# A change to a kernel

A Trainium2 kernel in raw Bass. Each change is traced through the code before it is run; then its result is given, and at the end why.

## The inputs

From the reference program:

~~~python
kernel_name = 'mk_metaformer_d2_conv_nhwc128_r2_41f5a6'
~~~

The reference program's inputs, by name, type and shape:

~~~text
x: float32 [1, 256, 256, 64]
L0_conv_mask: float32 [1, 256, 256]
L0_conv_ln_in_w: float32 [64]
L0_conv_ln_in_b: float32 [64]
L0_conv_w_ap: float32 [64, 64]
L0_conv_b_ap: float32 [64]
L0_conv_w_ag: float32 [64, 64]
L0_conv_b_ag: float32 [64]
L0_conv_w_bp: float32 [64, 64]
L0_conv_b_bp: float32 [64]
L0_conv_w_bg: float32 [64, 64]
L0_conv_b_bg: float32 [64]
L0_conv_ln_out_w: float32 [64]
L0_conv_ln_out_b: float32 [64]
L0_conv_w_z: float32 [64, 64]
L0_conv_b_z: float32 [64]
L0_conv_w_g: float32 [64, 64]
L0_conv_b_g: float32 [64]
L0_ffn_W: float32 [64, 64]
L0_ffn_V: float32 [64, 64]
L0_ffn_gamma: float32 [64]
L0_ffn_beta: float32 [64]
L1_conv_mask: float32 [1, 256, 256]
L1_conv_w_ap: float32 [64, 64]
L1_conv_b_ap: float32 [64]
L1_conv_w_ag: float32 [64, 64]
L1_conv_b_ag: float32 [64]
L1_conv_w_bp: float32 [64, 64]
L1_conv_b_bp: float32 [64]
L1_conv_w_bg: float32 [64, 64]
L1_conv_b_bg: float32 [64]
L1_conv_w_g: float32 [64, 64]
L1_conv_b_g: float32 [64]
L1_conv_w_z: float32 [64, 64]
L1_conv_b_z: float32 [64]
L1_conv_ln_in_w: float32 [64]
L1_conv_ln_in_b: float32 [64]
L1_conv_ln_out_w: float32 [64]
L1_conv_ln_out_b: float32 [64]
L1_ffn_router_w: float32 [64, 8]
L1_ffn_router_b: float32 [8]
L1_ffn_expert_w: float32 [8, 64, 64]
L1_ffn_expert_b: float32 [8, 64]
~~~

## The kernel

This version passes the check below. Parts that the changes do not touch are left out, as marked.

~~~python
from contextlib import ExitStack
import numpy as np
import concourse.bass as bass
from concourse import mybir
F32 = mybir.dt.float32
BF16 = mybir.dt.bfloat16
I32 = mybir.dt.int32
ALU = mybir.AluOpType
ACT = mybir.ActivationFunctionType
AX = mybir.AxisListType
P = 128
N = 256
C = 64
H = 2
R = 4
G = N // R
BLK = 32
NB = N // BLK
RB = NB // H
CH = 2
E = 8
class Scope(ExitStack):
# ... lines 23 to 25 left out
    def sb(self, name, shape, dt=F32):
        return self.enter_context(self.nc.sbuf_tensor(f"{self.tag}_{name}", shape, dt))
    def ps(self, name, shape=(P, 512), dt=F32):
        return self.enter_context(self.nc.psum_tensor(f"{self.tag}_{name}", list(shape), dt))
    def sem(self, name):
        self.sems.append(self.nc.alloc_semaphore(f"{self.tag}_{name}"))
        return self.sems[-1]
# ... lines 33 to 37 left out
def over(ap, n):
    return ap.unsqueeze(len(ap.shape)).to_broadcast(list(ap.shape) + [n])
def constants(nc, ident, ones3, numbers):
    with Scope(nc, "cst") as m:
        made, rows_made = m.sem("made"), m.sem("rows_made")
# ... lines 43 to 80 left out
def prepare_weights(nc, tag, weight, bias3, blocks, gain, offset, ident):
    width = len(blocks) * H * C
    with Scope(nc, tag) as m:
# ... lines 84 to 89 left out
        zeroed, loaded, rows, summed, step = (m.sem(n) for n in ("zeroed", "loaded", "rows", "summed", "step"))
        n_loads = len(blocks) * H * 4 + 2 * H
        cuts = [(at, min(at + 512, width)) for at in range(0, width, 512)]
        with nc.Block() as block:
            @block.sync
            def _(sp):
                sp.wait_ge(zeroed, 3)
                for k, (matrix, bias) in enumerate(blocks):
                    for h in range(H):
                        at = (k * H + h) * C
# ... lines 100 to 113 left out
            def _(dve):
# ... lines 115 to 127 left out
                dve.tensor_scalar(weight[:], weight[:], gain_col[:], None, ALU.mult).then_inc(step, 1)
                at = 3
                dve.wait_ge(step, at)
                for q in range(3):
                    dve.tensor_copy(part[q][:], bias_rows[:]).then_inc(step, 1)
                    at += 1
                    dve.wait_ge(step, at)
                    if q < 2:
                        dve.tensor_tensor(bias_rows[:], bias_rows[:], part[q][:], ALU.subtract).then_inc(step, 1)
                        at += 1
                        dve.wait_ge(step, at)
# ... lines 139 to 146 left out
def layer_norm(m, tiles, kind, numbers):
# ... lines 148 to 151 left out
    counted, var_made, known, seen = (m.sem(n) for n in ("ln_counted", "ln_var_made", "ln_known", "ln_seen"))
    def find_variances(dve, n, q, tokens):
# ... lines 154 to 157 left out
        dve.sem_inc(seen, 1)
# ... lines 159 to 162 left out
        dve.tensor_scalar(var[q][:], moments[:, :, 1], *kind, ALU.mult, ALU.add).then_inc(var_made, 1)
    def find_scales(pool, n, q):
        pool.wait_ge(var_made, n + 1)
        pool.tensor_tensor(rstd[q][:], var[q][:], numbers[:, 0:1].to_broadcast([P, tiles]), ALU.pow).then_inc(known, 1)
    return find_variances, find_scales, rstd, known
def quads(eng, unit):
    with eng.Fori(0, G // 4 - 1) as t:
        for j in range(4):
            unit(t * 4 + j, t, j, 3)
    for j in range(4):
        unit(G - 4 + j, G // 4 - 1, j, 3 - j)
def quads_peeled(eng, unit):
    for j in range(4):
        unit(j, 0, j, 3, j > 0)
    with eng.Fori(1, G // 4 - 1) as t:
        for j in range(4):
            unit(t * 4 + j, t, j, 3, True)
    for j in range(4):
# ... lines 181 to 186 stand in the diff
        prepare_weights(nc, tag + "p", weight, bias3,
                        [(w["w_ag"], w["b_ag"]), (w["w_bg"], w["b_bg"]), (w["w_ap"], w["b_ap"]),
                         (w["w_bp"], w["b_bp"]), (w["w_g"], w["b_g"])], w["ln_in_w"], w["ln_in_b"],
                        ident)
        mask_sb = m.sb("mask", [P, H, N])
        b_stage = m.sb("b_stage", [P, 2, H, C // CH, BLK, CH])
        xs = [m.sb(f"x{q}", [P, H, R, C]) for q in range(4)]
        xn = [m.sb(f"xn{q}", [P, R, H, C]) for q in range(2)]
        zt = [m.sb(f"zt{q}", [P, R * P]) for q in range(2)]
        sig = m.sb("sig", [P, R, 4 * C])
        prod = m.sb("prod", [P, R, 2, H, C])
        gs = [m.sb(f"gs{q}", [P, H, R, C]) for q in range(2)]
        find_variances, find_scales, rstd, known = layer_norm(m, H * R, DOUBLE, numbers)
        tp = [m.ps(f"tp{q}") for q in range(2)]
        pg = [m.ps(f"pg{q}") for q in range(2)]
        pv = [m.ps(f"pv{i}") for i in range(R)]
        mask_in = m.sem("mask_in")
        x_in = [m.sem(f"x_in{q}") for q in range(4)]
        xn_made, xt_made, zt_made = m.sem("xn_made"), m.sem("xt_made"), m.sem("zt_made")
        v_made, sig_made, prod_made, g_made, gs_made = (
            m.sem(n) for n in ("v_made", "sig_made", "prod_made", "g_made", "gs_made"))
        gs_stored = [m.sem(f"gs_stored{q}") for q in range(2)]
        a_made, b_made = m.sem("a_made"), m.sem("b_made")
        b_stored = [m.sem(f"b_stored{q}") for q in range(2)]
        with nc.Block() as block:
            @block.sync
            def _(sp):
# ... lines 214 to 249 stand in the diff
                dve.sem_inc(a_made, 1)
                dve.sem_inc(b_made, 1)
                def measure(n, t, j):
                    dve.wait_ge(x_in[j], 16 * (t + 1))
                    find_variances(dve, n, j % 2, [xs[j][:, h, i, :] for h in range(H) for i in range(R)])
                def rescale(n, j):
                    dve.wait_ge(known, n + 1)
                    dve.tensor_tensor(xn[j % 2][:].rearrange("p i h c -> p h i c"), xs[j][:],
                                      over(rstd[j % 2][:].rearrange("p (h i) -> p h i", h=H), C),
                                      ALU.mult).then_inc(xn_made, 1)
                def product(u, i):
                    dve.wait_ge(sig_made, u * R + i + 1)
                    dve.tensor_tensor(prod[:, i].rearrange("p a h c -> p (a h c)"), pv[i][:, 4 * C:8 * C],
                                      sig[:, i, :], ALU.mult).then_inc(prod_made, 1)
# ... lines 264 to 267 left out
                def unit(u, t, j, ahead):
                    if ahead:
                        rescale(u + 1, (j + 1) % 4)
                    for i in range(R):
                        if i == 0:
                            dve.wait_ge(a_made, u + 1)
                        if i == R // 2:
                            dve.wait_ge(b_made, u + 1)
                        product(u, i)
                        if i == 1 and ahead > 2:
                            measure(u + 3, t + (j + 3) // 4, (j + 3) % 4)
                quads(dve, unit)
            @block.gpsimd
            def _(pool):
# ... lines 282 to 285 left out
                def mask_rows(u, part, buf, row):
                    i0, n = part * (R // 2), R // 2
                    pool.wait_ge(prod_made, u * R + R + i0 + n)
                    by = mask_sb[:, :, bass.ds(u * R + i0, n)]
                    pool.tensor_tensor(a_res[:, :, :, bass.ds(u * R + i0, n)].rearrange("p h c i -> p i h c"),
                                       prod[:, i0:i0 + n, 0], over(by.rearrange("p h i -> p i h"), C), ALU.mult)
                    for h in range(H):
                        ins = pool.tensor_tensor(
                            b_stage[:, buf, h, :, bass.ds(row + i0, n), :].rearrange("p n i c -> p i n c"),
                            prod[:, i0:i0 + n, 1, h, :].rearrange("p i (n c) -> p i n c", c=CH),
                            over(over(mask_sb[:, h, bass.ds(u * R + i0, n)], C // CH), CH), ALU.mult)
                    ins.then_inc(b_made if part else a_made, 1)
                def unit(u, j, ahead, buf, row):
                    mask_rows(u, 0, buf, row)
                    if ahead > 2:
                        find_scales(pool, u + 3, (j + 3) % 2)
                    mask_rows(u, 1, buf, row)
# ... lines 303 to 309 stand in the diff
                            unit(blk * (BLK // R) + t * 4 + j, j, 3, blk % 2, (t * 4 + j) * R)
                    if last:
                        for j in range(4):
                            unit(G - 4 + j, j, 3 - j, blk % 2, BLK - 4 * R + j * R)
            @block.tensor
            def _(pe):
                def flip(n, q):
                    pe.wait_ge(xn_made, n + 5)
                    for i in range(R):
                        ins = pe.transpose(tp[q][:, i * P:(i + 1) * P],
                                           xn[q][:, i].rearrange("p h c -> p (h c)"), ident[:])
                    ins.then_inc(xt_made, 1)
# ... lines 322 to 336 left out
                def unit(u, t, j, ahead):
                    for i in range(R):
                        if i == 2 and ahead:
                            flip(u + 1, (j + 1) % 2)
                        project(u, j % 2, i)
                quads(pe, unit)
            @block.scalar
            def _(act):
                act.sem_inc(gs_made, 2)
                act.sem_inc(gs_stored[0], 16)
                act.sem_inc(gs_stored[1], 16)
                def take(n, q):
                    act.wait_ge(xt_made, n + 1)
                    act.activation(zt[q][:], tp[q][:], ACT.Copy).then_inc(zt_made, 1)
                take(0, 0)
                def unit(u, t, j, ahead):
                    q = j % 2
                    for i in range(R):
                        if i == 3 and ahead:
                            take(u + 1, 1 - q)
                        act.wait_ge(v_made, u * R + i + 1)
                        act.activation(sig[:, i, :], pv[i][:, 0:4 * C], ACT.Sigmoid).then_inc(sig_made, 1)
                    act.wait_ge(g_made, u + 1)
                    act.wait_ge(gs_stored[q], (t * 2 + j // 2 + 1) * 16)
                    act.activation(gs[q][:].rearrange("p h i c -> p i h c"),
                                   pg[q][:].rearrange("p (i h c) -> p i h c", i=R, h=H),
                                   ACT.Sigmoid).then_inc(gs_made, 1)
                    act.wait_ge(gs_made, u + 3)
                    act.dma_start(gate_dram[:, :, bass.ds(u * R, R), :], gs[q][:]).then_inc(gs_stored[q], 16)
# ... lines 366 to 368 left out
def conv_combine(nc, tag, x, w, a_res, b_dram, gate_dram, out, ident, ones3, numbers):
    TI = P
    TILES = [(h, ih) for h in range(H) for ih in range(N // TI)]
    STEPS = 16
    SR = TI // STEPS
    SC = C // STEPS
    SUBS = SC // CH
    PAIRS = SR // 2
    ROUNDS = len(TILES) + 1
    last_step = len(TILES) * STEPS - 1
    rows = [t.rearrange("p h i c -> p (h i) c") for t in (x, gate_dram, out)]
    with Scope(nc, tag) as m:
# ... lines 381 to 390 left out
        tp = [m.ps(f"tp{q}") for q in range(2)]
        po = [m.ps(f"po{q}") for q in range(2)]
# ... lines 393 to 396 left out
        pn_made, pt_made, pt_copied, o_made, gated, added, stored = (
# ... lines 398 to 411 left out
        def behind(part, r, t, q, first):
# ... lines 413 to 423 left out
        def slot(n, tile, i=None):
            at = (n - tile * STEPS) * SR
            return bass.ds(at, SR) if i is None else bass.ds(at + i, 1)
        with nc.Block() as block:
# ... lines 428 to 440 left out
            def _(pe):
                pe.sem_inc(pt_made, 1)
                def add_up(r, s, q):
# ... lines 444 to 446 left out
                    for j in range(SUBS):
                        pe.wait_ge(b_in[j], (n + 1) * 16)
                        for c in range(CH):
                            at = (j * CH + c) * TI
# ... lines 451 to 455 left out
                def flip(n, half, q, tile):
                    pe.wait_ge(pn_made, n + 1)
                    for j in range(PAIRS):
                        ins = pe.transpose(tp[q][:, j * P:(j + 1) * P],
                                           pn[:, 2 * j:2 * j + 2, :].rearrange("p i c -> p (i c)"), ident[:])
                    ins.then_inc(pt_made, 1)
# ... lines 462 to 500 left out
            def _(pool):
                def rescaling(n, half, q, tile):
                    find_scales(pool, n, q)
                def add(n, half, q, tile):
                    pool.wait_ge(gated, n + 3)
                    pool.wait_ge(x_in[q], (half + 1) * 16)
                    at = ptile[tile % 2][:, slot(n, tile), :]
# ... lines 508 to 514 left out
            def _(act):
# ... lines 516 to 530 left out
                def store(n, half, q, tile):
                    act.wait_ge(added, n + 1)
                    act.dma_start(rows[2][:, bass.ds(n * SR, SR), :],
                                  ptile[tile % 2][:, slot(n, tile), :]).then_inc(stored, 16)
                    if not isinstance(n, int) or n + 2 <= last_step:
                        fetch_gate(n + 2, q)
# ... lines 537 to 549 left out
def scan_input(nc, tag, x, w_t, gamma, beta, wx, scale, shift, ident, numbers):
    with Scope(nc, tag) as m:
# ... lines 552 to 554 left out
        xs = [m.sb(f"x{q}", [P, H, R, C]) for q in range(4)]
        xn = [m.sb(f"xn{q}", [P, R, H, C]) for q in range(2)]
# ... lines 557 to 562 left out
        tp = [m.ps(f"tp{q}") for q in range(2)]
        po = [m.ps(f"po{q}") for q in range(2)]
# ... lines 565 to 567 left out
        w_in, zeroed, w_made = m.sem("w_in"), m.sem("zeroed"), m.sem("w_made")
        xn_made, xt_made, zt_made, o_made, wx_made, counted = (
            m.sem(n) for n in ("xn_made", "xt_made", "zt_made", "o_made", "wx_made", "counted"))
# ... lines 571 to 586 left out
        with nc.Block() as block:
# ... lines 588 to 596 left out
            def _(dve):
                at = 0
# ... lines 599 to 623 left out
                def unit(u, t, j, ahead):
                    if ahead:
                        rescale(u + 1, (j + 1) % 4)
                    if ahead > 2:
                        measure(u + 3, t + (j + 3) // 4, (j + 3) % 4)
                    count(u)
# ... lines 630 to 650 left out
            def _(pool):
# ... lines 652 to 654 left out
                def unit(u, t, j, ahead):
                    if ahead > 2:
                        find_scales(pool, u + 3, (j + 3) % 2)
# ... lines 658 to 661 left out
            def _(pe):
                def flip(n, q):
                    pe.wait_ge(xn_made, n + 5)
                    for i in range(R):
                        ins = pe.transpose(tp[q][:, i * P:(i + 1) * P], xn[q][:, i].rearrange("p h c -> p (h c)"),
                                           ident[:])
                    ins.then_inc(xt_made, 1)
                flip(0, 0)
                pe.wait_ge(w_in, 16 * 3 * H)
                def unit(u, t, j, ahead):
                    q = j % 2
                    pe.wait_ge(zt_made, u + 1)
                    pe.wait_ge(wx_made, u + 1)
                    pe.matmul(po[q][:], weight[:], zt[q][:], start=True, stop=True).then_inc(o_made, 1)
                    if ahead:
                        flip(u + 1, 1 - q)
# ... lines 678 to 683 left out
            def _(act):
                act.sem_inc(wx_made, 2)
                def take(n, q):
                    act.wait_ge(xt_made, n + 1)
                    act.activation(zt[q][:], tp[q][:], ACT.Copy).then_inc(zt_made, 1)
                take(0, 0)
                def unit(u, t, j, ahead):
                    q = j % 2
                    act.wait_ge(o_made, u + 1)
                    act.activation(wx[:, :, bass.ds(u * R, R)].rearrange("p s i -> p i s"),
                                   po[q][:].rearrange("p (i s) -> p i s", i=R), ACT.Copy).then_inc(wx_made, 1)
                    if ahead:
                        take(u + 1, 1 - q)
                quads(act, unit)
def scan(nc, tag, v_t, wx, scale, shift, y_dram):
    STEPS = 64
# ... lines 700 to 703 left out
    LANES = SH * 2
    CLOSE = 2.0 ** -18
    with Scope(nc, tag) as m:
# ... lines 707 to 715 left out
        pl = [m.ps(f"lane{q}") for q in range(LANES)]
        pc = m.ps("count")
        v_in, zeroed, started, product, summed, y_made, ends_made, check, counted, again_made = (
# ... lines 719 to 721 left out
        CHECKS = 5
# ... lines 723 to 749 left out
        with nc.Block() as block:
# ... lines 751 to 773 left out
            def _(dve):
# ... lines 775 to 800 left out
                def run(sweep):
# ... lines 802 to 806 left out
                    at = sweep * CHECKS
# ... lines 808 to 858 left out
def add_scan(nc, tag, x, y_dram, out, ident):
    GB = BLK // R
    with Scope(nc, tag) as m:
        yb = [m.sb(f"y{q}", [P, P, BLK]) for q in range(2)]
        xs = [m.sb(f"x{q}", [P, H, R, C]) for q in range(4)]
        tp = [m.ps(f"tp{q}") for q in range(2)]
        y_in = [m.sem(f"y_in{q}") for q in range(2)]
        x_in = [m.sem(f"x_in{q}") for q in range(4)]
        stored = [m.sem(f"stored{q}") for q in range(4)]
        flipped, added, y_used = m.sem("flipped"), m.sem("added"), m.sem("y_used")
        with nc.Block() as block:
            @block.sync
            def _(sp):
                with sp.Fori(0, G // 4) as t:
                    for j in range(4):
                        sp.wait_ge(stored[j], (t + 1) * 16)
                        sp.dma_start(xs[j][:], x[:, :, bass.ds((t * 4 + j) * R, R), :]).then_inc(x_in[j], 16)
            @block.gpsimd
            def _(pool):
                pool.sem_inc(y_used, 2)
                with pool.Fori(0, NB // 2) as b2:
                    for buf in range(2):
                        pool.wait_ge(y_used, b2 * 2 + buf + 1)
                        pool.dma_start(yb[buf][:], y_dram[:, bass.ds(b2 * 2 + buf, 1)]
                                      .rearrange("p b s i -> p (b s) i")).then_inc(y_in[buf], 16)
            @block.tensor
            def _(pe):
                with pe.Fori(0, NB // 2) as b2:
                    for buf in range(2):
                        pe.wait_ge(y_in[buf], (b2 + 1) * 16)
                        for g in range(GB):
# ... lines 890 to 894 left out
                            if g == GB - 1:
                                pe.wait_ge(flipped, n + 1)
                                pe.sem_inc(y_used, 1)
            @block.vector
            def _(dve):
                dve.sem_inc(added, 2)
                with dve.Fori(0, G // 4) as t:
                    for j in range(4):
# ... lines 903 to 905 left out
                        at = xs[j][:].rearrange("p h i c -> p i h c")
                        dve.tensor_tensor(at, tp[j % 2][:].rearrange("p (i h c) -> p i h c", i=R, h=H), at,
                                          ALU.add).then_inc(added, 1)
            @block.scalar
            def _(act):
                for j in range(4):
                    act.sem_inc(stored[j], 16)
                with act.Fori(0, G // 4) as t:
                    for j in range(4):
                        n = t * 4 + j
                        act.wait_ge(added, n + 3)
                        act.dma_start(out[:, :, bass.ds(n * R, R), :], xs[j][:]).then_inc(stored[j], 16)
                for j in range(4):
# ... lines 919 to 943 stand in the diff
        second = m.sb("second", [P, T, E])
        work = m.sb("work", [P, T, E])
        top = m.sb("top", [P, 2, T])
        pick = m.sb("pick", [P, T])
        gap = m.sb("gap", [P, T])
        share = m.sb("share", [P, 2, T])
        shares = m.sb("shares", [P, 2, T * E])
        wt = [m.sb(f"wt{q}", [T * E, P]) for q in range(2)]
# ... lines 952 to 986 stand in the diff
                    at += 1
                    dve.wait_ge(made, at)
                    if q < 2:
                        dve.tensor_tensor(router_rows[:], router_rows[:], part[:, q, :], ALU.subtract).then_inc(made, 1)
                        at += 1
                        dve.wait_ge(made, at)
                for q in range(3):
                    ins = dve.tensor_copy(router3[32 * q:32 * q + 32, :], part[32 * q:32 * q + 32, q, :])
# ... lines 995 to 1001 stand in the diff
        stored = [m.sem(f"stored{q}") for q in range(4)]
        xe_used = m.sem("xe_used")
        ROUTE_STEPS = 14
        with nc.Block() as block:
            @block.sync
            def _(sp):
                sp.sem_inc(out_made, 4)
                with sp.Fori(0, G // 4) as t:
                    for j in range(4):
                        n = t * 4 + j
                        sp.wait_ge(out_made, n + 1)
                        sp.dma_start(xs[j][:], x[:, :, bass.ds(n * R, R), :]).then_inc(x_in[j], 16)
            @block.vector
            def _(dve):
                def measure(n, t, j):
                    dve.wait_ge(x_in[j], 16 * (t + 1))
                    find_variances(dve, n, j % 2, [xs[j][:, h, i, :] for h in range(H) for i in range(R)])
                def choose(n, part):
                    base = n * ROUTE_STEPS
                    def after(step):
                        dve.wait_ge(route, base + step)
                    def candidates(largest):
                        return dve.tensor_tensor(work[:], logit[:], over(largest, E), ALU.is_ge)
                    def rank_them():
                        return dve.tensor_tensor(work[:], work[:], rank[:].unsqueeze(1).to_broadcast([P, T, E]),
# ... lines 1027 to 1033 stand in the diff
                        after(2)
                        candidates(top[:, 0, :]).then_inc(route, 1)
                        after(3)
                        rank_them().then_inc(route, 1)
                        after(4)
                        dve.tensor_reduce(pick[:], work[:], AX.X, ALU.max).then_inc(route, 1)
                    if part == 2:
                        after(5)
                        dve.tensor_tensor(first[:], work[:], over(pick[:], E), ALU.is_ge).then_inc(route, 1)
                        after(6)
                        dve.scalar_tensor_tensor(logit[:], first[:], -FAR, logit[:], ALU.mult, ALU.add
                                                 ).then_inc(route, 1)
                        after(7)
                        dve.tensor_reduce(top[:, 1, :], logit[:], AX.X, ALU.max).then_inc(route, 1)
                    if part == 3:
                        after(8)
                        dve.tensor_tensor(gap[:], top[:, 1, :], top[:, 0, :], ALU.subtract).then_inc(gap_made, 1)
                        candidates(top[:, 1, :]).then_inc(route, 1)
                        after(9)
                        rank_them().then_inc(route, 1)
                    if part == 4:
                        after(10)
                        dve.tensor_reduce(pick[:], work[:], AX.X, ALU.max).then_inc(route, 1)
                        after(11)
                        dve.tensor_tensor(second[:], work[:], over(pick[:], E), ALU.is_ge).then_inc(route, 1)
                    if part == 5:
                        after(12)
                        dve.wait_ge(share_made, n + 1)
                        dve.tensor_tensor(first[:], first[:], over(share[:, 0, :], E), ALU.mult).then_inc(route, 1)
                        dve.tensor_tensor(second[:], second[:], over(share[:, 1, :], E), ALU.mult).then_inc(route, 1)
                        after(14)
                        dve.tensor_tensor(shares[:], twofold(first), twofold(second), ALU.add).then_inc(w_made, 1)
                def twofold(t):
# ... lines 1067 to 1089 stand in the diff
                for part in range(6):
                    choose(0, part)
# ... lines 1092 to 1107 stand in the diff
            def _(pool):
                def rescale(n, j):
                    find_scales(pool, n, j % 2)
                    pool.wait_ge(known, n + 1)
                    pool.wait_ge(xt_made, n + 1)
                    pool.tensor_tensor(xn[:].rearrange("p i h c -> p h i c"), xs[j][:],
                                       over(rstd[j % 2][:].rearrange("p (h i) -> p h i", h=H), C),
                                       ALU.mult).then_inc(xn_made, 1)
                rescale(0, 0)
                rescale(1, 1)
                def unit(u, t, j, ahead):
                    if ahead > 1:
                        rescale(u + 2, (j + 2) % 4)
                quads(pool, unit)
            @block.scalar
            def _(act):
                for j in range(4):
# ... lines 1125 to 1136 stand in the diff
                    act.activation(share[:, 1, :], gap[:], ACT.Sigmoid).then_inc(share_made, 1)
# ... lines 1138 to 1154 stand in the diff
            @block.tensor
# ... lines 1156 to 1220 stand in the diff
    def scratch(name, shape):
        return nc.dram_tensor(name, shape, F32, kind="Internal").ap()
    b_dram = scratch("b_scratch", [H, C // CH, P, H, RB, BLK, CH])
    gate_dram = scratch("gate_scratch", [P, H, N, C])
    t0 = scratch("after_conv0", [P, H, N, C])
    y_dram = scratch("scan_scratch", [P, NB, P, BLK])
    t1 = scratch("after_scan", [P, H, N, C])
    t2 = scratch("after_conv1", [P, H, N, C])
    with ExitStack() as s:
        ident = s.enter_context(nc.sbuf_tensor("ident", [P, P], F32))
        ones3 = s.enter_context(nc.sbuf_tensor("ones3", [P, P], BF16))
        numbers = s.enter_context(nc.sbuf_tensor("numbers", [P, 1], F32))
        constants(nc, ident, ones3, numbers)
        for layer, (x, y) in enumerate([(a["x"], t0), (t1, t2)]):
            w = {k: a[f"L{layer}_conv_{k}"] for k in CONV}
            with nc.sbuf_tensor(f"a_res{layer}", [P, H, C, N], F32) as a_res:
# ... lines 1237 to 1239 left out
            if layer == 0:
                with nc.sbuf_tensor("wx", [P, P, N], F32) as wx, nc.sbuf_tensor("bn_scale", [P, 1], F32) as scale, \
                        nc.sbuf_tensor("bn_shift", [P, 1], F32) as shift:
# ... lines 1243 to 1268 left out
~~~

## The check

Each version is built for the chip and then run in the instruction-level simulator with its race detector on. The run must end, and the outputs must be finite and agree with the reference within bounds. A version can fail by a data race, a semaphore race, a deadlock, NaN or inf, wrong values, a read of memory that it has not written, or a refusal by the build. The simulator fills memory that was never written with NaN and refuses most reads of bytes that still belong to an earlier tile.

## Change 1, to the kernel above

~~~diff
--- before.py
+++ after.py
@@ -181,6 +181,9 @@
         unit(G - 4 + j, G // 4 - 1, j, 3 - j, True)
 def conv_project(nc, tag, x, mask, w, a_res, b_dram, gate_dram, ident, ones3, numbers):
     W_COLS = 10 * C
+    PER = BLK // R
+    PIECE = C // CH // PER
+    B_STORED = 16 * H * PER
     with Scope(nc, tag) as m:
         weight = m.sb("weight", [P, W_COLS])
         bias3 = m.sb("bias3", [P, W_COLS], BF16)
@@ -214,36 +217,36 @@
                 sp.dma_start(mask_sb[:], mask).then_inc(mask_in, 16)
                 sp.sem_inc(xn_made, 4)
                 for buf in range(2):
-                    sp.sem_inc(b_stored[buf], 16 * H)
+                    sp.sem_inc(b_stored[buf], B_STORED)
                 def load(n, j):
                     sp.wait_ge(xn_made, n + 1)
                     sp.dma_start(xs[j][:], x[:, :, bass.ds(n * R, R), :]).then_inc(x_in[j], 16)
-                def store_b(row_half, blk, buf, groups):
-                    sp.wait_ge(b_made, groups + 1)
+                def store_b(blk, piece):
+                    chunks = bass.ds(piece * PIECE, PIECE)
                     for k in range(H):
-                        sp.dma_start(b_dram[row_half, :, :, k, bass.ds(blk, 1)].rearrange("n p b i c -> p n (b i c)"),
-                                     b_stage[:, buf, k].rearrange("p n i c -> p n (i c)")).then_inc(b_stored[buf], 16)
+                        sp.dma_start(b_dram[blk // RB, chunks, :, k, blk % RB].rearrange("n p i c -> p n (i c)"),
+                                     b_stage[:, blk % 2, k, chunks].rearrange("p n i c -> p n (i c)")
+                                     ).then_inc(b_stored[blk % 2], 16)
                 AHEAD = 3
-                PER = BLK // R
                 for n in range(AHEAD):
                     load(n, n)
-                for row_half in range(H):
-                    last = row_half == H - 1
-                    with sp.Fori(0, RB // 2 - 1 if last else RB // 2) as b2:
-                        for buf in range(2):
-                            first = row_half * RB * PER + (b2 * 2 + buf) * PER
-                            for g in range(PER):
-                                load(first + g + AHEAD, (g + AHEAD) % 4)
-                            store_b(row_half, b2 * 2 + buf, buf, first + PER)
+                for blk in range(NB):
+                    last = blk == NB - 1
+                    with sp.Fori(0, PER // 4 - 1 if last else PER // 4) as t:
+                        for j in range(4):
+                            load(blk * PER + t * 4 + j + AHEAD, (j + AHEAD) % 4)
+                            if blk > 0:
+                                sp.wait_ge(b_made, blk * PER + 1)
+                                store_b(blk - 1, t * 4 + j)
                     if last:
-                        for buf in range(2):
-                            first = G - (2 - buf) * PER
-                            for g in range(PER):
-                                if first + g + AHEAD < G:
-                                    load(first + g + AHEAD, (g + AHEAD) % 4)
-                            store_b(row_half, RB - 2 + buf, buf, first + PER)
+                        load(G - 1, 3)
+                        for piece in range(PER - 4, PER):
+                            store_b(blk - 1, piece)
+                        sp.wait_ge(b_made, G + 1)
+                        with sp.Fori(0, PER) as piece:
+                            store_b(blk, piece)
                 for buf in range(2):
-                    sp.wait_ge(b_stored[buf], 16 * H * (NB // 2 + 1))
+                    sp.wait_ge(b_stored[buf], B_STORED * (NB // 2 + 1))
             @block.vector
             def _(dve):
                 dve.sem_inc(prod_made, R)
@@ -303,7 +306,7 @@
                 per = BLK // R // 4
                 for blk in range(NB):
                     if blk >= 2:
-                        pool.wait_ge(b_stored[blk % 2], (blk // 2 + 1) * 16 * H)
+                        pool.wait_ge(b_stored[blk % 2], (blk // 2 + 1) * B_STORED)
                     last = blk == NB - 1
                     with pool.Fori(0, per - 1 if last else per) as t:
                         for j in range(4):
@@ -919,25 +922,23 @@
                     act.wait_ge(stored[j], 16 * (G // 4 + 1))
 def experts(nc, tag, x, router_w, router_b, expert_w, expert_b, out, ident, ones3, numbers):
     T = H * R
-    TH = 4
-    PAIRS = E // 2
-    ROUNDS = (T // TH) * PAIRS
     FAR = 1e30
     F16 = mybir.dt.float16
     with Scope(nc, tag) as m:
-        router = m.sb("router", [P, E])
+        router = m.sb("router", [P, H * E])
         router3 = m.sb("router3", [P, E], BF16)
         router_rows = m.sb("router_rows", [P, E])
         part = m.sb("part", [P, 3, E], BF16)
-        expert = m.sb("expert", [P, PAIRS, C])
-        expert_bias = m.sb("expert_bias", [T * E, T, C])
-        spread = m.sb("spread", [P, T, PAIRS, 2, C], F16)
+        expert = m.sb("expert", [P, E, P])
+        expert_bias = m.sb("expert_bias", [T * E, R, P])
+        spread = m.sb("spread", [P, R, E, P], F16)
         twice = m.sb("twice", [P, T * E])
         rank = m.sb("rank", [P, E])
         xs = [m.sb(f"x{q}", [P, H, R, C]) for q in range(4)]
         xn = m.sb("xn", [P, R, H, C])
-        xt = [m.sb(f"xt{q}", [P, T, P]) for q in range(4)]
-        xe = [m.sb(f"xe{q}", [P, TH, P]) for q in range(2)]
+        xt = [m.sb(f"xt{q}", [P, R * P]) for q in range(4)]
+        xe = [m.sb(f"xe{q}", [P, R * P]) for q in range(2)]
+        yt = m.sb("yt", [P, R * P])
         find_variances, find_scales, rstd, known = layer_norm(m, T, PLAIN, numbers)
         logit = m.sb("logit", [P, T, E])
         first = m.sb("first", [P, T, E])
@@ -952,35 +953,42 @@
         wt16 = [m.sb(f"wt16{q}", [P, P], F16) for q in range(2)]
         whole16 = m.sb("whole16", [P, P], F16)
         outs = [m.sb(f"out{q}", [P, H, R, C]) for q in range(4)]
-        tp = [m.ps(f"tp{q}") for q in range(2)]
-        pl = m.ps("logits")
-        pw = m.ps("turned")
+        tp = m.ps("tp")
+        tb = m.ps("tb")
+        pr = m.ps("routing")
+        pl, pw = pr[:, 0:T * E], pr[:, P:2 * P]
         pb = [m.ps(f"spread{q}") for q in range(2)]
         po = [m.ps(f"po{q}") for q in range(2)]
         zeroed, loaded, made = (m.sem(n) for n in ("zeroed", "loaded", "made"))
-        n_loads = 2 + 3 + E + T * E
+        n_loads = H + 3 + H * E + T
         with nc.Block() as block:
             @block.sync
             def _(sp):
-                sp.wait_ge(zeroed, 5)
-                sp.dma_start(router[0:C, :], router_w).then_inc(loaded, 16)
+                sp.wait_ge(zeroed, 6)
+                for h in range(H):
+                    sp.dma_start(router[h * C:(h + 1) * C, h * E:(h + 1) * E], router_w).then_inc(loaded, 16)
                 for q in range(3):
                     sp.dma_start(router_rows[32 * q:32 * q + 1, :], router_b.unsqueeze(0)).then_inc(loaded, 16)
-                for e in range(E):
-                    sp.dma_start(expert[(e % 2) * C:(e % 2 + 1) * C, e // 2, :], expert_w[e]).then_inc(loaded, 16)
-                for t in range(T):
-                    sp.dma_start(expert_bias[t * E:(t + 1) * E, t, :], expert_b).then_inc(loaded, 16)
+                for h in range(H):
+                    for e in range(E):
+                        sp.dma_start(expert[h * C:(h + 1) * C, e, h * C:(h + 1) * C], expert_w[e]).then_inc(loaded, 16)
+                    for i in range(R):
+                        at = (i * H + h) * E
+                        sp.dma_start(expert_bias[at:at + E, i, h * C:(h + 1) * C], expert_b).then_inc(loaded, 16)
             @block.vector
             def _(dve):
-                for t in (router, router_rows, expert_bias, router3):
+                for t in (router, router_rows, expert, expert_bias, router3):
                     dve.memset(t[:], 0.0).then_inc(zeroed, 1)
                 for e in range(E):
                     ins = dve.memset(rank[:, e:e + 1], float(E - e))
                 ins.then_inc(zeroed, 1)
                 dve.tensor_tensor(twice[:], ident[:, 0:C], ident[:, C:2 * C], ALU.add).then_inc(made, 1)
                 dve.wait_ge(made, 1)
-                dve.tensor_copy(spread[:].rearrange("p t a b c -> p (t a b) c"), over(twice[:], C)).then_inc(made, 1)
-                dve.wait_ge(loaded, 16 * (1 + 3 + E + T))
+                by_tile = twice[:].rearrange("p (i h e) -> p i e h", h=H, e=E)
+                for i in range(R):
+                    ins = dve.tensor_copy(spread[:, i].rearrange("p e (h c) -> p e h c", h=H), over(by_tile[:, i], C))
+                ins.then_inc(made, 1)
+                dve.wait_ge(loaded, 16 * n_loads)
                 at = 2
                 for q in range(3):
                     dve.tensor_copy(part[:, q, :], router_rows[:]).then_inc(made, 1)
@@ -995,7 +1003,8 @@
                 ins.then_inc(made, 1)
         center_weights(nc, tag + "c", [router[:], expert[:].rearrange("p a c -> p (a c)")], ident, po)
         x_in = [m.sem(f"x_in{q}") for q in range(4)]
-        xn_made, xt_made, xt_copied, l_made = m.sem("xn_made"), m.sem("xt_made"), m.sem("xt_copied"), m.sem("l_made")
+        xn_made, xt_made, xt_copied, l_made, y_copied, y_turned = (
+            m.sem(n) for n in ("xn_made", "xt_made", "xt_copied", "l_made", "y_copied", "y_turned"))
         gap_made, share_made, w_made, w_turned, w_copied, w_split, spread_made, xe_made, o_made, out_made, route = (
             m.sem(n) for n in ("gap_made", "share_made", "w_made", "w_turned", "w_copied", "w_split", "spread_made",
                                "xe_made", "o_made", "out_made", "route"))
@@ -1027,7 +1036,7 @@
                                                  ALU.mult)
                     if part == 0:
                         dve.wait_ge(l_made, n + 1)
-                        dve.tensor_copy(logit[:].rearrange("p t e -> p (t e)"), pl[:, 0:T * E]).then_inc(route, 1)
+                        dve.tensor_copy(logit[:].rearrange("p t e -> p (t e)"), pl).then_inc(route, 1)
                         after(1)
                         dve.tensor_reduce(top[:, 0, :], logit[:], AX.X, ALU.max).then_inc(route, 1)
                     if part == 1:
@@ -1067,23 +1076,22 @@
                     return t[:].rearrange("p t e -> p (t e)").unsqueeze(1).to_broadcast([P, 2, T * E])
                 def split(n, q):
                     dve.wait_ge(w_turned, n + 1)
-                    dve.tensor_copy(wt[q][:], pw[0:T * E, 0:P])
-                    dve.tensor_copy(whole16[:], pw[:, 0:P]).then_inc(w_split, 1)
+                    dve.tensor_copy(wt[q][:], pw[0:T * E, :])
+                    dve.tensor_copy(whole16[:], pw).then_inc(w_split, 1)
                     dve.wait_ge(w_split, n * 2 + 1)
                     dve.tensor_copy(wt16[q][0:C, :], whole16[0:C, :])
-                    dve.tensor_tensor(wt16[q][C:P, :], pw[C:P, 0:P], whole16[C:P, :], ALU.subtract
+                    dve.tensor_tensor(wt16[q][C:P, :], pw[C:P, :], whole16[C:P, :], ALU.subtract
                                       ).then_inc(w_split, 1)
-                def scale_inputs(u, j, k):
-                    dve.wait_ge(spread_made, u * ROUNDS + k + 1)
-                    dve.wait_ge(xe_used, u * ROUNDS + k + 1)
-                    dve.tensor_tensor(xe[k % 2][:].rearrange("p t s -> p (t s)"), pb[k % 2][:],
-                                      xt[j][:, (k // PAIRS) * TH:(k // PAIRS + 1) * TH, :]
-                                      .rearrange("p t s -> p (t s)"), ALU.mult).then_inc(xe_made, 1)
+                def scale_inputs(u, j, e):
+                    dve.wait_ge(spread_made, u * E + e + 1)
+                    dve.wait_ge(xe_used, u * E + e + 1)
+                    dve.tensor_tensor(xe[e % 2][:], pb[e % 2][:], xt[j][:], ALU.mult).then_inc(xe_made, 1)
                 def finish(n, t, j):
-                    dve.wait_ge(o_made, n + 1)
+                    dve.wait_ge(y_turned, n + 2)
                     dve.wait_ge(stored[j], (t + 1) * 16)
-                    dve.tensor_tensor(outs[j][:].rearrange("p h i c -> p (h i c)"), po[j % 2][:],
-                                      xs[j][:].rearrange("p h i c -> p (h i c)"), ALU.add).then_inc(out_made, 1)
+                    dve.tensor_tensor(outs[j][:].rearrange("p h i c -> p i h c"),
+                                      tb[:].rearrange("p (i h c) -> p i h c", i=R, h=H),
+                                      xs[j][:].rearrange("p h i c -> p i h c"), ALU.add).then_inc(out_made, 1)
                 dve.sem_inc(xe_made, 2)
                 measure(0, 0, 0)
                 measure(1, 0, 1)
@@ -1092,16 +1100,16 @@
                 split(0, 0)
                 measure(2, 0, 2)
                 def unit(u, t, j, ahead, behind):
-                    for k in range(ROUNDS):
-                        scale_inputs(u, j, k)
-                        if k == 1 and behind:
+                    for e in range(E):
+                        scale_inputs(u, j, e)
+                        if e == 3 and behind:
                             finish(u - 1, t - 1 if j == 0 else t, (j + 3) % 4)
-                        if k < 6 and ahead:
-                            choose(u + 1, k)
-                        if k == 5 and ahead > 2:
+                        if e < 6 and ahead:
+                            choose(u + 1, e)
+                        if e == 6 and ahead:
+                            split(u + 1, (j + 1) % 2)
+                        if e == 7 and ahead > 2:
                             measure(u + 3, t + (j + 3) // 4, (j + 3) % 4)
-                        if k == 6 and ahead:
-                            split(u + 1, (j + 1) % 2)
                 quads_peeled(dve, unit)
                 finish(G - 1, G // 4 - 1, 3)
             @block.gpsimd
@@ -1125,12 +1133,11 @@
                     act.sem_inc(stored[j], 16)
                 def take(n, j):
                     act.wait_ge(xt_made, n + 2)
-                    for b in range(2):
-                        for h in range(H):
-                            ins = act.activation(xt[j][b * C:(b + 1) * C, h * R:(h + 1) * R, :]
-                                                 .rearrange("p t s -> p (t s)"), tp[j % 2][h * C:(h + 1) * C, :],
-                                                 ACT.Copy)
-                    ins.then_inc(xt_copied, 1)
+                    act.activation(xt[j][:], tp[:], ACT.Copy).then_inc(xt_copied, 1)
+                def take_outputs(n, j):
+                    act.wait_ge(o_made, n + 1)
+                    act.wait_ge(y_turned, n + 1)
+                    act.activation(yt[:], po[j % 2][:], ACT.Copy).then_inc(y_copied, 1)
                 def weigh(n):
                     act.wait_ge(gap_made, n + 1)
                     act.activation(share[:, 0, :], gap[:], ACT.Sigmoid, scale=-1.0)
@@ -1138,17 +1145,21 @@
                 def store(n, j):
                     act.wait_ge(out_made, n + 5)
                     act.dma_start(out[:, :, bass.ds(n * R, R), :], outs[j][:]).then_inc(stored[j], 16)
+                act.sem_inc(y_copied, 2)
                 take(0, 0)
+                take(1, 1)
                 weigh(0)
-                take(1, 1)
                 def unit(u, t, j, ahead, behind):
                     if behind:
-                        store(u - 1, (j + 3) % 4)
+                        take_outputs(u - 1, (j + 3) % 4)
                     if ahead > 1:
                         take(u + 2, (j + 2) % 4)
                     if ahead:
                         weigh(u + 1)
+                    if behind:
+                        store(u - 1, (j + 3) % 4)
                 quads_peeled(act, unit)
+                take_outputs(G - 1, 3)
                 store(G - 1, 3)
                 for j in range(4):
                     act.wait_ge(stored[j], 16 * (G // 4 + 1))
@@ -1156,65 +1167,74 @@
             def _(pe):
                 pe.sem_inc(xt_made, 1)
                 pe.sem_inc(xe_used, 2)
-                def flip(n, j):
+                def flip(n):
                     pe.wait_ge(xn_made, n + 1)
+                    pe.wait_ge(xt_copied, n + 1)
                     for i in range(R):
-                        ins = pe.transpose(tp[j % 2][:, i * P:(i + 1) * P], xn[:, i].rearrange("p h c -> p (h c)"),
-                                           ident[:])
+                        ins = pe.transpose(tp[:, i * P:(i + 1) * P], xn[:, i].rearrange("p h c -> p (h c)"), ident[:])
                     ins.then_inc(xt_made, 1)
                 def rate(n, j):
-                    pe.matmul(pl[:, 0:T * E], ones3[:], router3[:].unsqueeze(1).to_broadcast([P, T, E]),
-                              start=True, stop=True)
-                    pe.wait_ge(xt_copied, n + 1)
-                    for t in range(T):
-                        ins = pe.matmul(pl[:, t * E:(t + 1) * E], xt[j][:, t, :], router[:], start=False, stop=True,
-                                        skip_group_check=True)
+                    pe.matmul(pl, ones3[:], router3[:].unsqueeze(1).to_broadcast([P, T, E]), start=True, stop=True)
+                    pe.wait_ge(xt_copied, n + 2)
+                    for i in range(R):
+                        ins = pe.matmul(pl[:, i * H * E:(i + 1) * H * E], xt[j][:, i * P:(i + 1) * P], router[:],
+                                        start=False, stop=True, skip_group_check=True)
                     ins.then_inc(l_made, 1)
                 def turn_shares(n):
                     pe.wait_ge(w_made, n + 1)
-                    pe.transpose(pw[:, 0:P], shares[:].rearrange("p b t -> p (b t)"), ident[:]).then_inc(w_turned, 1)
-                def spread_out(u, q, k):
-                    if k == 0:
+                    pe.transpose(pw, shares[:].rearrange("p b t -> p (b t)"), ident[:]).then_inc(w_turned, 1)
+                def spread_out(u, q, e):
+                    if e == 0:
                         pe.wait_ge(w_split, u * 2 + 2)
-                    pe.wait_ge(xe_made, u * ROUNDS + k + 1)
-                    for j in range(TH):
-                        ins = pe.matmul(pb[k % 2][:, j * P:(j + 1) * P],
-                                        spread[:, (k // PAIRS) * TH + j, k % PAIRS].rearrange("p b c -> p (b c)"),
-                                        wt16[q][:], start=True, stop=True)
+                    pe.wait_ge(xe_made, u * E + e + 1)
+                    for i in range(R):
+                        ins = pe.matmul(pb[e % 2][:, i * P:(i + 1) * P], spread[:, i, e, :], wt16[q][:],
+                                        start=True, stop=True)
                     ins.then_inc(spread_made, 1)
-                def add_experts(u, q, k):
-                    pe.wait_ge(xe_made, u * ROUNDS + k + 3)
-                    for j in range(TH):
-                        t = (k // PAIRS) * TH + j
-                        ins = pe.matmul(po[q][:, t * C:(t + 1) * C], xe[k % 2][:, j, :], expert[:, k % PAIRS, :],
-                                        start=False, stop=True, skip_group_check=True)
-                    ins.then_inc(xe_used, 1)
-                    if k == ROUNDS - 1:
-                        pe.wait_ge(xe_used, (u + 1) * ROUNDS + 2)
+                def add_bias(u, q):
+                    pe.wait_ge(y_copied, u + 1)
+                    for i in range(R):
+                        pe.matmul(po[q][:, i * P:(i + 1) * P], expert_bias[:, i, :], wt[q][:], start=True, stop=True)
+                def add_expert(u, q, e):
+                    pe.wait_ge(xe_made, u * E + e + 3)
+                    pe.matmul(po[q][:], expert[:, e, :], xe[e % 2][:], start=False, stop=True,
+                              skip_group_check=True).then_inc(xe_used, 1)
+                    if e == E - 1:
+                        pe.wait_ge(xe_used, (u + 1) * E + 2)
                         pe.sem_inc(o_made, 1)
-                flip(0, 0)
+                def turn_outputs(n):
+                    pe.wait_ge(y_copied, n + 3)
+                    pe.wait_ge(out_made, n + 4)
+                    for i in range(R):
+                        ins = pe.transpose(tb[:, i * P:(i + 1) * P], yt[:, i * P:(i + 1) * P], ident[:])
+                    ins.then_inc(y_turned, 1)
+                pe.sem_inc(xt_copied, 1)
+                pe.sem_inc(y_turned, 1)
+                flip(0)
                 rate(0, 0)
+                flip(1)
                 turn_shares(0)
-                flip(1, 1)
                 rate(1, 1)
                 spread_out(0, 0, 0)
-                def unit(u, t, j, ahead):
+                def unit(u, t, j, ahead, behind):
                     q = j % 2
-                    pe.wait_ge(out_made, u + 3)
-                    pe.matmul(po[q][:], wt[q][:], expert_bias[:].rearrange("k t c -> k (t c)"), start=True, stop=True)
-                    for k in range(ROUNDS):
-                        if k + 1 < ROUNDS:
-                            spread_out(u, q, k + 1)
+                    add_bias(u, q)
+                    for e in range(E):
+                        if e + 1 < E:
+                            spread_out(u, q, e + 1)
                         elif ahead:
                             spread_out(u + 1, 1 - q, 0)
-                        if k == 2 and ahead > 1:
-                            flip(u + 2, (j + 2) % 4)
-                        if k == 4 and ahead > 1:
+                        if e == 1 and behind:
+                            turn_outputs(u - 1)
+                        if e == 2 and ahead > 1:
+                            flip(u + 2)
+                        if e == 4 and ahead > 1:
                             rate(u + 2, (j + 2) % 4)
-                        if k == 6 and ahead:
+                        if e == 6 and ahead:
                             turn_shares(u + 1)
-                        add_experts(u, q, k)
-                quads(pe, unit)
+                        add_expert(u, q, e)
+                quads_peeled(pe, unit)
+                turn_outputs(G - 1)
 CONV = ["ln_in_w", "ln_in_b", "w_ap", "b_ap", "w_ag", "b_ag", "w_bp", "b_bp", "w_bg", "b_bg", "ln_out_w",
         "ln_out_b", "w_z", "b_z", "w_g", "b_g"]
 def build(nc, a, out):
~~~

### Trace

1. Hunks in order.
 - conv_project constants: PER = 8, PIECE = 32/8 = 4, B_STORED = 16·2·8 = 256.
 - sp in conv_project: b_stage is stored in pieces of 4 chunks; `b_made`, `b_stored`, `xn_made`, `x_in` counts.
 - pool: its wait on `b_stored` scales with B_STORED.
 - experts buffers: block-diagonal router, expert and expert_bias; spread, xt and xe reshaped; new yt. PSUM: tp, tb, pr (holding pl and pw), pb×2, po×2.
 - setup: loads, memsets, spread.
 - semaphores: `y_copied`, `y_turned` added.
 - dve: choose, split, scale_inputs, finish and unit change.
 - act: take, take_outputs, new store order.
 - pe: flip, rate, turn_shares, spread_out, add_bias, add_expert, turn_outputs, prologue and unit.

2. Does the new sp loop load each x once? For blk 0 it loads 3..10, and for blk 1 it loads 11..18. For blk 7 one trip loads 59..62, then `load(G - 1, 3)`. Slot (j+3)%4 equals n%4. All 64 loads are covered.

3. Can `sp.wait_ge(b_made, blk * PER + 1)` stall a load that mask_rows needs? At blk 1 the wait is for 9, so unit 7 must finish. DVE unit 7 measures 10, and load 11 is already issued. For piece 7 of block 0, load 18 waits `xn_made` 19, so rescale(14), which is in unit 13. Pool waits for that piece only at unit 16, through (2//2+1)·256 = 512. No cycle. At blk 7 pool waits 4·256: the seed plus blocks 1, 3 and 5. The final waits are 5·256 per buffer, which match. Only whole-block totals are awaited, and the next block in the same buffer is stored only after pool's wait on `b_stored` for the one before it, so in-flight DMAs sharing the semaphore cannot meet a wait early. Shapes: source [P,4,64], destination [P,4,64]. This hunk closes.

4. Setup counts. `zeroed` gets 5 memsets + 1 = 6, as sp waits. Loads are 2+3+16+8 = 29, and n_loads = 2+3+16+8 = 29. `made` reaches 2 after twice and spread. Expert is memset before its diagonal blocks are loaded, so the off-diagonal blocks hold zero. center_weights is left out; nothing is concluded about its handling of width 1024.

5. Does the token order agree? `rate` writes columns i·16 + h·8 + e; expert_bias rows are (i·2+h)·8; `by_tile` reads (i h e). The transposes give (h c) on partitions, and finish reads tb as (i h c). All agree. PSUM is 7 banks. SBUF grows by 3 KiB for expert and 2 KiB for yt, and shrinks by 8 KiB for xt.

6. Are tp and xt safe with a single tp? flip(n) waits `xt_copied` n+1 with one seeded, so take(n-1) is done. take waits `xt_made` n+2 with one seeded. rate waits n+2. xt[j] is rewritten four units on, after scale_inputs(n-4). These lines close it.

7. Output chain. take_outputs(n) waits o_made n+1 and y_turned n+1 (seed 1), so yt has been read. turn_outputs(n) waits y_copied n+3 (seed 2) and out_made n+4 (seed 4), so yt is full and tb was consumed by finish(n-1). finish waits y_turned n+2. add_bias(u) waits y_copied u+1, so output u-2 has left po[q].
 Deadlock? In unit u, PE at e=1 needs take_outputs(u-1), which needs o_made from unit u-1 and turn_outputs(u-2), both earlier on PE. ACT reaches it after store(u-2), whose finish ran in DVE unit u-1. DVE's finish(u-1) at e=3 needs PE's e=1 and, through `stored[j]`, ACT's store of unit u-5. weigh(u+1) precedes choose(u+1, 5), and turn_shares(u+1) at e=6 follows that. No cycle appears, the last unit included.

8. pl and pw now share a bank. In steady state rate(u+2) at e=4 runs after `w_split` for split(u), and after scale_inputs(u,3), hence after choose(u+1,0). In the prologue, `turn_shares(0)` is followed by `rate(1, 1)`. Its first matmul writes pl with no wait, while split(0,0) may start reading pw as soon as w_turned is 1. xt_copied 3 is already reached, because take(1,1) precedes weigh(0) on ACT. No line orders that PE write against DVE's reads of pw. The byte ranges are disjoint (columns 0..63 and 128..255), but the bank and quadrants are the same, and the Trainium skill's PSUM page calls an overlap there a collision. Whether the two windows meet depends on timing.

9. Written bits in po. add_bias runs, for i = 0..3, `pe.matmul(po[q][:, i * P:(i + 1) * P], expert_bias[:, i, :], wt[q][:], start=True, stop=True)`. The output is 128 columns × 128 partitions, and all four lie in one 2 KiB bank. Does each start touch only its own columns? The Trainium skill's PSUM page says a first matmul clears the bits over the whole bank on the quadrants written, while leaving the data.
 - i=0 sets bits for 0..127.
 - i=1 clears the bank and sets 128..255.
 - i=2 clears and sets 256..383.
 - i=3 clears and sets 384..511.
 Afterwards only columns 384..511 have their bits set.

10. The next write is add_expert with e=0: `pe.matmul(po[q][:], expert[:, e, :], xe[e % 2][:], start=False, ...)` over 512 columns. Columns 0..383 have clear bits, so the product overwrites the bias and sets the bits. Columns 384..511 add. Experts 1..7 then add correctly everywhere. Thus i = 0, 1, 2 lose the weighted expert bias and i = 3 keeps it, in every unit and for both po banks. The replaced code had one 512-column start matmul, so all bits were set. The numbers stay finite. The loss is harmless only if expert_b is zero or tiny, which the printed inputs do not show.

11. Remaining starts. rate uses one start over all 64 columns, then start=False within it, uninterrupted on PE; this is sound. spread_out starts four times but never accumulates. The transposes only overwrite.

12. Ranking. The lost bias occurs on every schedule and in every unit. The prologue bank overlap comes earlier but depends on timing, and on disjoint columns being judged by bank. The forecast is finite, wrong outputs for three of every four i positions, with the bank conflict as the second candidate.

Verdict before the run: it gives wrong values (chance of passing: 10 in 100).

### Result

The version failed with a data race.

~~~text
PsumBankConflict: PSUM bank conflict (core 0): DVE READ(ex_routing) and the earlier PE WRITE(ex_routing) both use PSUM bank 2, partitions 0-31, and nothing orders them: the earlier instruction is PE instruction #5286 and engine DVE is only synchronized with PE instructions through #5281.
Prior Instruction I-25829 :  PE Matmult out=[dt.float32@ex_routing_set+48:[[512, 128], [1, 16]]] in=[dt.float32@ex_router_set:[[16, 128], [1, 16]], dt.float32@ex_xt1_set+384:[[512, 128], [1, 128]]] start_tensor_calc=False stop_tensor_calc=True tile_size=(128, 128) tile_position=(0, 0)  update:S[ex_l_made]++1
Current Instruction I-24366 : DVE TensorCopy wait:S[ex_w_turned]>=1 out=[dt.float32@ex_wt0_set:[[128, 64], [1, 128]]] in=[dt.float32@ex_routing_set+128:[[512, 64], [1, 128]]] 
~~~

## Trying a fix

Step 8: PE #5286 is the last matmul of `rate(1, 1)` (ex_routing+48, ex_xt1); the unordered DVE TensorCopy, reading ex_routing+128, is in `split(0, 0)`. A `w_split` wait of 2 must order them. Steps 9 and 10 still hold: `add_bias` may start its bank only once.

~~~diff
--- before.py
+++ after.py
@@ -1195,5 +1195,6 @@
                     pe.wait_ge(y_copied, u + 1)
                     for i in range(R):
-                        pe.matmul(po[q][:, i * P:(i + 1) * P], expert_bias[:, i, :], wt[q][:], start=True, stop=True)
+                        pe.matmul(po[q][:, i * P:(i + 1) * P], expert_bias[:, i, :], wt[q][:], start=i == 0,
+                                  stop=True, skip_group_check=True)
                 def add_expert(u, q, e):
                     pe.wait_ge(xe_made, u * E + e + 3)
@@ -1215,4 +1216,5 @@
                 flip(1)
                 turn_shares(0)
+                pe.wait_ge(w_split, 2)
                 rate(1, 1)
                 spread_out(0, 0, 0)
~~~

`split(0, 0)` needs only `turn_shares(0)`, so the wait for 2 closes no cycle and puts both halves of the split before `rate(1, 1)`. In `add_bias`, i=0 clears the bank; i=1 to 3 then overwrite and set their own columns, so every expert adds to the bias. No space or count changes. The left-out `center_weights`, with its wider operands, remains the main risk. Chance of passing: 88 in 100.

The patched version passed the check.

The run confirms that both hunks together pass; the patched version was not run on a chip. The wait cures the race and gives up only an overlap of `rate(1, 1)` with `split(0, 0)`, which the shared bank forbids anyway. The `add_bias` hunk mends steps 9 and 10 by the written-bits rule, but no run tested it alone, so no run proves that it was needed. The printed lines show no further place to mend.

## Why change 1 failed

The deciding rule is in the Trainium skill's PSUM page: two engines conflict by bank and quadrant, even at disjoint columns. On a chip an overlap in time raises `PSUM_COLLISION` and corrupts reads, so harm is possible; not run there. Before the change `pl` and `pw` were separate PSUM tensors, `logits` and `turned`, in separate banks, so this pair needed no order.

The trace in hindsight. Step 8 reached the exact pair: "No line orders that PE write against DVE's reads of pw." The false move was in step 12, which took step 8's remark on timing ("Whether the two windows meet depends on timing"), true of a chip, for a condition of the check too, and ranked the pair second. The check runs with a race detector, and the message reports that "nothing orders them", so a missing wait was enough. The pair also stands in the prologue, before `quads_peeled(pe, unit)` and any output that could be compared.

Steps 9 and 10 describe a separate fault, and by the PSUM page's rule it holds. No run shows it: the failing run stopped earlier, and the patched version already has `start=i == 0`, under which the bits are cleared once, before any bias column that must be kept.

The other counts hold on recount: 64 loads, 29 setup loads, 7 PSUM banks, `b_stored` at 256 per block.

To carry over. When two PSUM tiles are merged into one bank, look for an order between every two accesses by different engines to the same quadrant of that bank, reads and the prologue included, and treat a missing order as a fault whatever the likely timing.
